# Block-diagonal Gram sums on PE column tiles, layer-2 LayerNorm moments moved to the vector engine, and reordered work around the gate-to-FFN boundary

A Trainium2 kernel in raw Bass, reviewed for correctness before it was run.

## The reference

~~~python
import numpy as np
import jax
import jax.numpy as jnp
def _softmax(x, axis=-1):
    return jax.nn.softmax(x, axis=axis)
def _gelu(x):
    return jax.nn.gelu(x, approximate=True)
def _silu(x):
    return jax.nn.silu(x)
def _sigmoid(x):
    return jax.nn.sigmoid(x)
def _layernorm(x, axis=-1, eps=1e-05):
    m = jnp.mean(x, axis=axis, keepdims=True)
    v = jnp.var(x, axis=axis, keepdims=True)
    return (x - m) / jnp.sqrt(v + eps)
def _scatter_add(tgt, idx, src, axis=0):
    return tgt.at[idx].add(src)
def _segment_sum(src, seg, n):
    return jax.ops.segment_sum(src, seg, n)
kernel_name = 'mk_macaron_d1_jaxref_r8_368061'
def setup_inputs(seed: int=0):
    np.random.seed(seed)
    _w = jnp.asarray
    def _L0_attn_setup():
        import jax, jax.numpy as jnp
        import numpy as np
        B, T, D = (8, 512, 128)
        def log_g(x):
            return jnp.where(x >= 0, jnp.log(jnp.maximum(x, 0) + 0.5), -jax.nn.softplus(-x))
        key = jax.random.key(seed)
        kx, kf, ki, kh = jax.random.split(key, 4)
        s = 1.0 / np.sqrt(D).astype(np.float32)
        return {'x': jax.random.normal(kx, (B, T, D), dtype=jnp.float32), 'Wf': jax.random.normal(kf, (D, D), dtype=jnp.float32) * s, 'Wi': jax.random.normal(ki, (D, D), dtype=jnp.float32) * s, 'Wh': jax.random.normal(kh, (D, D), dtype=jnp.float32) * s}
    _L0_attn_in = _L0_attn_setup()
    def _L0_ffn_setup():
        import jax, jax.numpy as jnp
        import numpy as np
        EPS = 1e-08
        def _ternary_linear(x, w):
            alpha = jnp.mean(jnp.abs(w))
            w_t = jnp.sign(w) * (jnp.abs(w) > 0.5 * alpha).astype(w.dtype)
            w_q = w + jax.lax.stop_gradient(w_t - w)
            d = x.shape[-1]
            rms = jnp.sqrt(jnp.sum(x * x, axis=-1, keepdims=True)) / jnp.sqrt(jnp.asarray(d, x.dtype))
            x_norm = x / (rms + EPS)
            return jnp.einsum('bsd,fd->bsf', x_norm, w_q)
        key = jax.random.key(seed)
        k1, k2, k3 = jax.random.split(key, 3)
        d_model, d_ff = (128, 512)
        B, S = (4, 512)
        x = jax.random.normal(k1, (B, S, d_model), dtype=jnp.float32)
        w_up = jax.random.normal(k2, (d_ff, d_model), dtype=jnp.float32) * 0.02
        w_down = jax.random.normal(k3, (d_model, d_ff), dtype=jnp.float32) * 0.02
        return {'x': x, 'w_up': w_up, 'w_down': w_down}
    _L0_ffn_in = _L0_ffn_setup()
    _d = {'L0_attn_x': _L0_attn_in['x'], 'L0_attn_Wf': _L0_attn_in['Wf'], 'L0_attn_Wi': _L0_attn_in['Wi'], 'L0_attn_Wh': _L0_attn_in['Wh'], 'L0_ffn_w_up': _L0_ffn_in['w_up'], 'L0_ffn_w_down': _L0_ffn_in['w_down']}
    _x0 = _d['L0_attn_x']
    _d['L0_attn_x'] = jax.random.normal(jax.random.fold_in(jax.random.key(seed), 1), (32, 256, 128), dtype=_x0.dtype)
    del _x0
    return _d
def reference(L0_attn_x, L0_attn_Wf, L0_attn_Wi, L0_attn_Wh, L0_ffn_w_up, L0_ffn_w_down):
    def _L0_attn_ref(x, Wf, Wi, Wh):
        import jax, jax.numpy as jnp
        import numpy as np
        B, T, D = (8, 512, 128)
        def log_g(x):
            return jnp.where(x >= 0, jnp.log(jnp.maximum(x, 0) + 0.5), -jax.nn.softplus(-x))
        log_f = jax.nn.log_sigmoid(jnp.einsum('btd,ed->bte', x, Wf))
        log_i = jax.nn.log_sigmoid(jnp.einsum('btd,ed->bte', x, Wi))
        log_tilde_h = log_g(jnp.einsum('btd,ed->bte', x, Wh))
        b, t, d = x.shape
        log_h0 = jnp.full((b, 1, d), jnp.log(jnp.float32(0.5)), dtype=x.dtype)
        log_values = jnp.concatenate([log_h0, log_i + log_tilde_h], axis=1)
        a_star = jnp.concatenate([jnp.zeros((b, 1, d), x.dtype), jnp.cumsum(log_f, axis=1)], axis=1)
        log_h0_plus_b_star = jax.lax.associative_scan(jnp.logaddexp, log_values - a_star, axis=1)
        log_h = a_star + log_h0_plus_b_star
        return jnp.exp(log_h)[:, 1:]
    def _L0_ffn_ref(x, w_up, w_down):
        import jax, jax.numpy as jnp
        import numpy as np
        EPS = 1e-08
        def _ternary_linear(x, w):
            alpha = jnp.mean(jnp.abs(w))
            w_t = jnp.sign(w) * (jnp.abs(w) > 0.5 * alpha).astype(w.dtype)
            w_q = w + jax.lax.stop_gradient(w_t - w)
            d = x.shape[-1]
            rms = jnp.sqrt(jnp.sum(x * x, axis=-1, keepdims=True)) / jnp.sqrt(jnp.asarray(d, x.dtype))
            x_norm = x / (rms + EPS)
            return jnp.einsum('bsd,fd->bsf', x_norm, w_q)
        h = jax.nn.gelu(_ternary_linear(x, w_up), approximate=False)
        return _ternary_linear(h, w_down)
    x = L0_attn_x
    x = x + 0.5 * _L0_ffn_ref(_layernorm(x, axis=-1), L0_ffn_w_up, L0_ffn_w_down)
    x = x + _L0_attn_ref(_layernorm(x, axis=-1), L0_attn_Wf, L0_attn_Wi, L0_attn_Wh)
    x = x + 0.5 * _L0_ffn_ref(_layernorm(x, axis=-1), L0_ffn_w_up, L0_ffn_w_down)
    return x
_drawn_inputs = setup_inputs
def setup_inputs(seed=0):
    import zlib
    import numpy as np
    out = dict(_drawn_inputs(seed))
    spreads = {}
    factors = {}
    for name, (base, spread) in spreads.items():
        noise = np.random.default_rng([zlib.crc32(name.encode()), seed]).standard_normal(out[name].shape)
        drawn = base * np.exp(spread * noise) if base else spread * noise
        out[name] = jnp.asarray(drawn.astype(out[name].dtype))
    for name, factor in factors.items():
        out[name] = (out[name] * factor).astype(out[name].dtype)
    return out
~~~

## The kernel before

This version passed the check below.

~~~python
from contextlib import ExitStack
import concourse.bass as bass
from concourse import mybir
F32 = mybir.dt.float32
F16 = mybir.dt.float16
BF16 = mybir.dt.bfloat16
ALU = mybir.AluOpType
ACT = mybir.ActivationFunctionType
AXIS = mybir.AxisListType
P = 128
TILES = 4
GT = TILES * P
LN_EPS = 1e-5
RMS_EPS = 1e-8
H_SPLIT = 256.0
XN_SPLIT = 4096.0
POOL_TILES = 2
OFF_DIAGONAL = -float(2 ** 60)
def build_macaron(nc, x_in, w_f, w_i, w_h, w_up, w_down, x_out):
    batch, seq, d = x_in.shape
    dff = w_up.shape[0]
    chunks = dff // P
    tiles = batch * seq // P
    groups = tiles // TILES
    assert d == P and chunks == 4 and GT % seq == 0 and groups % 2 == 0
    x_src = x_in.rearrange("b s d -> (b s) d").rearrange("(n p) d -> p n d", p=P)
    x_dst = x_out.rearrange("b s d -> (b s) d").rearrange("(n p) d -> p n d", p=P)
    with ExitStack() as ctx:
        def sb(name, shape, dt=F32):
            return ctx.enter_context(nc.sbuf_tensor(name, shape, dt))
        def sem(name):
            return ctx.enter_context(nc.semaphore(name))
        X = sb("X", [P, tiles, d])
        ident = sb("ident", [P, P])
        ident16 = sb("ident16", [P, P], BF16)
        off_diag = sb("off_diag", [P, TILES, P], BF16)
        ones = sb("ones", [P, P])
        half = sb("half", [P, 4 * TILES])
        minus_half = sb("minus_half", [P, TILES])
        up_raw = sb("up_raw", [P, chunks, d])
        down_raw = sb("down_raw", [P, dff])
        gate_raw = sb("gate_raw", [P, 3, d])
        below = sb("below", [P, dff])
        up_t = sb("up_t", [P, dff])
        down_t = sb("down_t", [P, dff])
        abs_sum = sb("abs_sum", [P, 2])
        limit = sb("limit", [P, 4])
        up_w = sb("up_w", [P, dff], F16)
        down_w = sb("down_w", [P, chunks, d], F16)
        gate_w = sb("gate_w", [P, 3, d])
        st = sb("st", [P, 3, 2, TILES, 6])
        mv = [sb(f"mv{l}", [P, tiles, 2]) for l in range(3)]
        neg_mean = [sb(f"neg_mean{l}", [P, tiles]) for l in range(3)]
        shift = sb("shift", [P, tiles])
        rstd = [sb(f"rstd{l}", [P, tiles]) for l in range(3)]
        var_eps = [sb(f"var_eps{l}", [P, 2, 4 * TILES]) for l in range(3)]
        root = [sb(f"root{l}", [P, 2, 4 * TILES]) for l in range(3)]
        den = [sb(f"den{l}", [P, 2, 2 * TILES]) for l in range(3)]
        xn = sb("xn", [P, 2, TILES, d])
        xt_hi = sb("xt_hi", [P, 2, GT], F16)
        xt_lo = sb("xt_lo", [P, 2, GT], F16)
        h_hi = sb("h_hi", [P, 2, chunks, GT], F16)
        h_lo = sb("h_lo", [P, 2, chunks, GT], F16)
        h_half = sb("h_half", [P, 2, chunks, GT], F16)
        square_junk = sb("square_junk", [P, 2, TILES, P], BF16)
        ssq = sb("ssq", [P, 2, TILES])
        rms = sb("rms", [P, 2, TILES])
        rms_den = sb("rms_den", [P, 2, TILES])
        y_scale = sb("y_scale", [P, 2, TILES])
        xt = sb("xt", [P, 2, GT])
        sig_h = sb("sig_h", [P, 2, GT])
        sig_i = sb("sig_i", [P, 2, GT])
        cand = sb("cand", [P, 2, GT])
        inject = sb("inject", [P, 2, GT])
        hidden = sb("hidden", [P, 2, GT])
        T = ctx.enter_context(nc.psum_tensor("T", [P, GT], F32))
        G = ctx.enter_context(nc.psum_tensor("G", [P, TILES, P], F32))
        U01 = ctx.enter_context(nc.psum_tensor("U01", [P, 2, GT], F32))
        U23 = ctx.enter_context(nc.psum_tensor("U23", [P, 2, GT], F32))
        Y = ctx.enter_context(nc.psum_tensor("Y", [P, 2, TILES, d], F32))
        U = [U01, U23]
        Z = [[U01[:, 0, :], U01[:, 1, :], U23[:, 0, :]],
             [U23[:, 1, :], Y[:, 0].rearrange("p t d -> p (t d)"), Y[:, 1].rearrange("p t d -> p (t d)")]]
        O = G
        x_loaded = [sem(f"x_loaded{g}") for g in range(groups)]
        x_stored = sem("x_stored")
        w_up_loaded, w_down_loaded, w_gate_loaded = sem("w_up_loaded"), sem("w_down_loaded"), sem("w_gate_loaded")
        consts_set, ident_zero = sem("consts_set"), sem("ident_zero")
        wsum_done, wtotal_done, limit_done = sem("wsum_done"), sem("wtotal_done"), sem("limit_done")
        below_done, ternary_done = sem("below_done"), sem("ternary_done")
        w_turned, w_taken = sem("w_turned"), sem("w_taken")
        stats_done = [sem(f"stats_done{l}") for l in range(3)]
        mv_done = [sem(f"mv_done{l}") for l in range(3)]
        var_set = [sem(f"var_set{l}") for l in range(3)]
        root_done = [sem(f"root_done{l}") for l in range(3)]
        den_done = [sem(f"den_done{l}") for l in range(3)]
        rstd_done = [sem(f"rstd_done{l}") for l in range(3)]
        shift_done, xn_act_ready = sem("shift_done"), sem("xn_act_ready")
        xn_ready, xt_ready, xt_taken, hi_ready = sem("xn_ready"), sem("xt_ready"), sem("xt_taken"), sem("hi_ready")
        up_ready, gelu_done = sem("up_ready"), sem("gelu_done")
        h_hi_done, h_lo_done, h_half_done = sem("h_hi_done"), sem("h_lo_done"), sem("h_half_done")
        gram_done, ssq_done, rms_ready = sem("gram_done"), sem("ssq_done"), sem("rms_ready")
        rms_den_done, y_scale_done = sem("rms_den_done"), sem("y_scale_done")
        down_done, ffn_added = sem("down_done"), sem("ffn_added")
        gate_ready, sig_done, cand_done = sem("gate_ready"), sem("sig_done"), sem("cand_done")
        inject_done, scan_done = sem("inject_done"), sem("scan_done")
        turned_back, rnn_added = sem("turned_back"), sem("rnn_added")
        block = ctx.enter_context(nc.Block())
        def cols(g, n=TILES):
            return slice(g * TILES, g * TILES + n)
        def links(l):
            return [(l, g, 1) for g in range(groups if l == 1 else 4)] + \
                   [(l, g, 2) for g in range(groups if l == 1 else 4, groups, 2)]
        def link_of(l, g):
            return next(i for i, (_, first, n) in enumerate(links(l)) if first <= g < first + n)
        def by_both(n):
            return groups + 2 <= n < 2 * groups
        def of_ffn(F):
            return F % groups
        @block.sync
        def _(sp):
            for g in range(groups):
                if g == 2:
                    sp.wait_ge(w_up_loaded, 16)
                    sp.wait_ge(w_down_loaded, 16)
                sp.dma_start(X[:, cols(g), :], x_src[:, cols(g), :]).then_inc(x_loaded[g], 16)
            for g in range(groups):
                sp.wait_ge(ffn_added, groups + g + 1)
                sp.dma_start(x_dst[:, cols(g), :], X[:, cols(g), :]).then_inc(x_stored, 16)
            sp.wait_ge(x_stored, 16 * groups)
        @block.gpsimd
        def _(pool):
            eng = nc.gpsimd
            eng.memset(ident[:], 0.0).then_inc(ident_zero, 1)
            eng.memset(ones[:], 1.0).then_inc(consts_set, 1)
            eng.memset(half[:], 0.5).then_inc(consts_set, 1)
            eng.memset(minus_half[:], -0.5).then_inc(consts_set, 1)
            pool.wait_ge(ident_zero, 1)
            eng.affine_select(out=ident[:], in_=ident[:], compare_op=ALU.not_equal, fill=1.0, base=0,
                              pattern=[[-1, P]], channel_multiplier=1).then_inc(consts_set, 1)
            def gram_constants():
                eng.memset(ident16[:], 0.0).then_inc(ident_zero, 1)
                eng.memset(off_diag[:], OFF_DIAGONAL).then_inc(ident_zero, 1)
                pool.wait_ge(ident_zero, 3)
                eng.affine_select(out=ident16[:], in_=ident16[:], compare_op=ALU.not_equal, fill=1.0, base=0,
                                  pattern=[[-1, P]], channel_multiplier=1).then_inc(consts_set, 1)
                eng.affine_select(out=off_diag[:], in_=off_diag[:], compare_op=ALU.not_equal, fill=0.0, base=0,
                                  pattern=[[0, TILES], [-1, P]], channel_multiplier=1).then_inc(consts_set, 1)
            def ln_roots(i, l, first, n):
                w, par, s = n * TILES, i % 2, XN_SPLIT ** -2
                var = mv[l][:, cols(first, w), 1]
                pool.wait_ge(mv_done[l], i + 1)
                eng.tensor_scalar(var_eps[l][:, par, 0:w], var, s * RMS_EPS ** 2, LN_EPS * s * RMS_EPS ** 2,
                                  ALU.mult, ALU.add).then_inc(var_set[l], 1)
                eng.tensor_scalar(var_eps[l][:, par, w:2 * w], var, s, 1.0, ALU.mult, ALU.mult).then_inc(var_set[l], 1)
                eng.tensor_scalar(neg_mean[l][:, cols(first, w)], mv[l][:, cols(first, w), 0], -1.0, 1.0,
                                  ALU.mult, ALU.mult).then_inc(var_set[l], 1)
                pool.wait_ge(var_set[l], 3 * (i + 1))
                eng.tensor_tensor(root[l][:, par, 0:2 * w], var_eps[l][:, par, 0:2 * w], half[:, 0:2 * w],
                                  ALU.pow).then_inc(root_done[l], 1)
                pool.wait_ge(root_done[l], i + 1)
                eng.tensor_tensor(den[l][:, par, 0:w], root[l][:, par, 0:w], root[l][:, par, w:2 * w],
                                  ALU.add).then_inc(den_done[l], 1)
            def rnn_scales(g):
                pool.wait_ge(var_set[1], 2 * (g + 1))
                eng.tensor_tensor(rstd[1][:, cols(g)], var_eps[1][:, g % 2, 0:TILES], minus_half[:],
                                  ALU.pow).then_inc(rstd_done[1], 1)
                pool.wait_ge(rstd_done[1], g + 1)
                eng.tensor_tensor(shift[:, cols(g)], neg_mean[1][:, cols(g)], rstd[1][:, cols(g)],
                                  ALU.mult).then_inc(shift_done, 1)
            def norm(n):
                l, g = divmod(n, groups)
                pool.wait_ge(rstd_done[l], link_of(l, g) + 1)
                if n >= 2:
                    pool.wait_ge(xt_ready, n - 1)
                for t in range(POOL_TILES if by_both(n) else TILES):
                    c = g * TILES + t
                    m = eng.tensor_scalar(xn[:, n % 2, t, :], X[:, c, :], neg_mean[l][:, c:c + 1], rstd[l][:, c:c + 1],
                                          ALU.add, ALU.mult)
                m.then_inc(xn_ready, 1)
            def rms_step(F):
                par = F % 2
                pool.wait_ge(ssq_done, F + 1)
                eng.tensor_tensor(rms[:, par, :], ssq[:, par, :], half[:, 0:TILES], ALU.pow).then_inc(rms_ready, 1)
                pool.wait_ge(rms_ready, F + 1)
                eng.tensor_scalar(rms_den[:, par, :], rms[:, par, :], 2.0 * (2.0 / dff) ** 0.5, 2.0 * H_SPLIT * RMS_EPS,
                                  ALU.mult, ALU.add).then_inc(rms_den_done, 1)
            def inject_step(g):
                pool.wait_ge(cand_done, g + 1)
                pool.wait_ge(sig_done, 3 * g + 2)
                if g >= 2:
                    pool.wait_ge(scan_done, g - 1)
                eng.tensor_tensor(inject[:, g % 2, :], sig_i[:, g % 2, :], cand[:, g % 2, :], ALU.mult).then_inc(inject_done, 1)
            gram_constants()
            ln_roots(0, *links(0)[0])
            norm(0)
            ln_roots(1, *links(0)[1])
            norm(1)
            ln_roots(2, *links(0)[2])
            for s in range(0, 3 * groups):
                k, r, q = s, s - groups, s - 2 * groups
                if s + 2 < 3 * groups:
                    norm(s + 2)
                if 0 <= r < groups:
                    inject_step(r)
                if 0 <= s - 13 < groups:
                    rnn_scales(s - 13)
                if k == 0:
                    ln_roots(3, *links(0)[3])
                if k + 4 < groups and k % 2 == 1:
                    ln_roots(link_of(0, k + 3), *links(0)[link_of(0, k + 3)])
                if 0 <= s - 28 < groups and (s < 32 or s % 2 == 0):
                    ln_roots(link_of(2, s - 28), *links(2)[link_of(2, s - 28)])
                if 0 <= k - 1 < groups:
                    rms_step(k - 1)
                if 0 <= q - 1 < groups:
                    rms_step(q - 1 + groups)
            rms_step(2 * groups - 1)
        @block.scalar
        def _(act):
            eng = nc.scalar
            eng.dma_start(up_raw[:], w_up.rearrange("(c p) d -> p c d", p=P)).then_inc(w_up_loaded, 16)
            eng.dma_start(down_raw[:], w_down).then_inc(w_down_loaded, 16)
            for n, w in enumerate((w_h, w_i, w_f)):
                eng.dma_start(gate_raw[:, n, :], w).then_inc(w_gate_loaded, 16)
            act.preload_act_table(ACT.Gelu)
            def high_part(F):
                n = F if F < groups else F + groups
                act.wait_ge(xt_ready, n + 1)
                if F >= 2:
                    act.wait_ge(up_ready, 2 * F - 2)
                eng.copy(xt_hi[:, F % 2, :], T[:]).then_inc(hi_ready, 1)
            def rnn_moments(g):
                act.wait_ge(mv_done[1], g + 1)
                if g >= 2:
                    act.wait_ge(rstd_done[1], g - 1)
                eng.activation(var_eps[1][:, g % 2, 0:TILES], mv[1][:, cols(g), 1], ACT.Copy, bias=LN_EPS).then_inc(var_set[1], 1)
                eng.mul(neg_mean[1][:, cols(g)], mv[1][:, cols(g), 0], -1.0).then_inc(var_set[1], 1)
            def norm_rest(n):
                g = n - groups
                act.wait_ge(shift_done, g + 1)
                act.wait_ge(xt_ready, n - 1)
                for t in range(POOL_TILES, TILES):
                    c = g * TILES + t
                    m = eng.activation(xn[:, n % 2, t, :], X[:, c, :], ACT.Identity, bias=shift[:, c:c + 1],
                                       scale=rstd[1][:, c:c + 1])
                m.then_inc(xn_act_ready, 1)
            def gelu(F, part):
                act.wait_ge(up_ready, 2 * F + part + 1)
                eng.activation(U[part][:], U[part][:], ACT.Gelu, scale=1.0 / XN_SPLIT).then_inc(gelu_done, 1)
            def h_high(F, part):
                act.wait_ge(gelu_done, 2 * F + part + 1)
                if F >= 2:
                    act.wait_ge(down_done, F - 1)
                eng.mul(h_hi[:, F % 2, 2 * part:2 * part + 2, :], U[part][:], H_SPLIT).then_inc(h_hi_done, 1)
            def copy_turned(g):
                act.wait_ge(xt_ready, groups + g + 1)
                if g >= 2:
                    act.wait_ge(gate_ready, 3 * (g - 1))
                eng.copy(xt[:, g % 2, :], T[:]).then_inc(xt_taken, 1)
            def gate(g, n):
                act.wait_ge(gate_ready, 3 * g + n + 1)
                if n == 1 and g >= 2:
                    act.wait_ge(inject_done, g - 1)
                out = (sig_h[:, g % 2, :], sig_i[:, g % 2, :], Z[g % 2][2])[n]
                eng.activation(out, Z[g % 2][n], ACT.Sigmoid).then_inc(sig_done, 1)
            def turned(n):
                if groups <= n < 2 * groups:
                    copy_turned(n - groups)
                elif n < 3 * groups:
                    high_part(n if n < groups else n - groups)
            def sum_squares(F):
                act.wait_ge(gram_done, F + 1)
                if F >= 2:
                    act.wait_ge(rms_ready, F - 1)
                for t in range(TILES):
                    m = eng.activation(square_junk[:, F % 2, t, :], G[:, t, :], ACT.Relu, accum_out=ssq[:, F % 2, t:t + 1])
                m.then_inc(ssq_done, 1)
            def ffn(F, n_next):
                gelu(F, 0)
                turned(n_next)
                h_high(F, 0)
                gelu(F, 1)
                h_high(F, 1)
                if F not in (0, groups):
                    sum_squares(F - 1)
            act.wait_ge(w_turned, 1)
            eng.copy(up_w[:], Y[:, 0].rearrange("p t d -> p (t d)")).then_inc(w_taken, 1)
            high_part(0)
            act.wait_ge(w_turned, 2)
            eng.copy(gate_w[:], G[:, 0:3, :]).then_inc(w_taken, 1)
            for k in range(groups):
                if k == 1:
                    act.wait_ge(w_turned, 3)
                    eng.copy(down_w[:], Y[:, 1]).then_inc(w_taken, 1)
                ffn(k, k + 1)
                if k >= 12:
                    rnn_moments(k - 12)
            act.preload_act_table(ACT.Sigmoid)
            for r in range(groups):
                if r + 1 < groups:
                    turned(groups + r + 1)
                for n in range(3):
                    gate(r, n)
                if r == 0:
                    sum_squares(groups - 1)
                if by_both(groups + r + 2):
                    norm_rest(groups + r + 2)
                if r + 4 < groups:
                    rnn_moments(r + 4)
            act.preload_act_table(ACT.Gelu)
            turned(2 * groups)
            for k in range(groups):
                ffn(groups + k, 2 * groups + k + 1)
            sum_squares(2 * groups - 1)
        @block.tensor
        def _(pe):
            pe.wait_ge(consts_set, 4)
            pe.wait_ge(wsum_done, 2)
            pe.matmul(G[:, 0, 0:2], ones[:], abs_sum[:], start=True, stop=True).then_inc(wtotal_done, 1)
            pe.wait_ge(ternary_done, 1)
            for c in range(chunks):
                m = pe.transpose(Y[:, 0, c, :], up_t[:, c * P:(c + 1) * P], ident[:])
            m.then_inc(w_turned, 1)
            def turn(n):
                pe.wait_ge(xn_ready, n + 1)
                if by_both(n):
                    pe.wait_ge(xn_act_ready, n - groups - 1)
                if n >= 1:
                    pe.wait_ge(xt_taken, n)
                for t in range(TILES):
                    m = pe.transpose(T[:, t * P:(t + 1) * P], xn[:, n % 2, t, :], ident[:])
                m.then_inc(xt_ready, 1)
            def up(F, part):
                n = F if F < groups else F + groups
                if part == 0:
                    pe.wait_ge(xt_taken, n + 1)
                if F == 0:
                    pe.wait_ge(w_taken, 1)
                elif F == groups:
                    pe.wait_ge(sig_done, 3 * groups - 4 + 2 * part)
                    pe.wait_ge(cand_done, groups - 1 + part)
                    pe.wait_ge(scan_done, groups - 1)
                else:
                    pe.wait_ge(h_lo_done, 2 * F + part - 1)
                for c in range(2):
                    f0 = (2 * part + c) * P
                    pe.matmul(U[part][:, c, :], up_w[:, f0:f0 + P], xt_hi[:, F % 2, :], start=True, stop=False)
                    m = pe.matmul(U[part][:, c, :], up_w[:, f0:f0 + P], xt_lo[:, F % 2, :], start=False, stop=True)
                m.then_inc(up_ready, 1)
            def gram(F):
                par = F % 2
                pe.wait_ge(h_lo_done, 2 * F + 2)
                pe.wait_ge(h_half_done, 2 * F + 2)
                if F == 0:
                    pe.wait_ge(consts_set, 6)
                    pe.wait_ge(w_taken, 2)
                elif F == groups:
                    pe.wait_ge(rnn_added, groups)
                if F >= 1:
                    pe.wait_ge(ssq_done, F)
                pe.matmul(G[:].rearrange("p t d -> p (t d)"), ident16[:], off_diag[:].rearrange("p t d -> p (t d)"),
                          start=True, stop=False)
                for t in range(TILES):
                    for c in range(chunks):
                        hi, half_, lo = (part[:, par, c, t * P:(t + 1) * P] for part in (h_hi, h_half, h_lo))
                        pe.matmul(G[:, t, :], hi, half_, start=False, stop=False)
                        m = pe.matmul(G[:, t, :], hi, lo, start=False, stop=(t == TILES - 1 and c == chunks - 1))
                m.then_inc(gram_done, 1)
            def down(F):
                par = F % 2
                if F == 0:
                    pe.wait_ge(w_taken, 3)
                if F >= 2:
                    pe.wait_ge(ffn_added, F - 1)
                for t in range(TILES):
                    for c in range(chunks):
                        for part in (h_hi, h_lo):
                            m = pe.matmul(Y[:, par, t, :], part[:, par, c, t * P:(t + 1) * P], down_w[:, c, :],
                                          start=(c == 0 and part is h_hi), stop=(c == chunks - 1 and part is h_lo))
                m.then_inc(down_done, 1)
            def gates(g):
                pe.wait_ge(xt_taken, groups + g + 1)
                if g >= 2:
                    pe.wait_ge(cand_done, g - 1)
                    pe.wait_ge(sig_done, 3 * (g - 1))
                    pe.wait_ge(scan_done, g - 1)
                elif g == 0:
                    pe.wait_ge(h_lo_done, 2 * groups)
                for n in range(3):
                    if g == 1 and n >= 1:
                        pe.wait_ge(ffn_added, groups - 2 + n)
                    pe.matmul(Z[g % 2][n], gate_w[:, n, :], xt[:, g % 2, :], start=True, stop=True).then_inc(gate_ready, 1)
            def turn_back(g):
                pe.wait_ge(scan_done, g + 1)
                if g == 0:
                    pe.wait_ge(ssq_done, groups)
                else:
                    pe.wait_ge(rnn_added, g)
                for t in range(TILES):
                    m = pe.transpose(O[:, t, :], hidden[:, g % 2, t * P:(t + 1) * P], ident[:])
                m.then_inc(turned_back, 1)
            turn(0)
            pe.wait_ge(w_gate_loaded, 48)
            pe.wait_ge(limit_done, 1)
            for n in range(3):
                m = pe.transpose(G[:, n, :], gate_raw[:, n, :], ident[:])
            m.then_inc(w_turned, 1)
            up(0, 0)
            turn(1)
            up(0, 1)
            pe.wait_ge(ternary_done, 2)
            for c in range(chunks):
                m = pe.transpose(Y[:, 1, c, :], down_t[:, c * P:(c + 1) * P], ident[:])
            m.then_inc(w_turned, 1)
            for k in range(1, groups):
                up(k, 0)
                turn(k + 1)
                up(k, 1)
                gram(k - 1)
                down(k - 1)
            for r in range(groups):
                turn(groups + r + 1)
                gates(r)
                if r >= 1:
                    turn_back(r - 1)
                if r == 0:
                    gram(groups - 1)
                    down(groups - 1)
            up(groups, 0)
            turn(2 * groups + 1)
            up(groups, 1)
            turn_back(groups - 1)
            for k in range(1, groups):
                up(groups + k, 0)
                if k + 1 < groups:
                    turn(2 * groups + k + 1)
                up(groups + k, 1)
                gram(groups + k - 1)
                down(groups + k - 1)
            gram(2 * groups - 1)
            down(2 * groups - 1)
        @block.vector
        def _(dve):
            vec = nc.vector
            def weight_sum(n):
                dve.wait_ge((w_up_loaded, w_down_loaded)[n], 16)
                vec.tensor_reduce(abs_sum[:, n:n + 1], down_raw[:] if n else up_raw[:].rearrange("p c d -> p (c d)"),
                                  AXIS.X, ALU.add, apply_absolute_value=True).then_inc(wsum_done, 1)
            def weight_limits():
                dve.wait_ge(wtotal_done, 1)
                for n in range(2):
                    for sign in range(2):
                        m = vec.tensor_scalar(limit[:, 2 * n + sign:2 * n + sign + 1], G[:, 0, n:n + 1],
                                              (0.5 if sign == 0 else -0.5) / (dff * d), None, ALU.mult)
                m.then_inc(limit_done, 1)
                dve.wait_ge(limit_done, 1)
            def ternary_below(n, raw):
                if n:
                    dve.wait_ge(ternary_done, n)
                vec.tensor_scalar(below[:], raw, limit[:, 2 * n + 1:2 * n + 2], None, ALU.is_lt).then_inc(below_done, 1)
            def ternary(n, raw, out):
                dve.wait_ge(below_done, n + 1)
                vec.scalar_tensor_tensor(out=out[:], in0=raw, scalar=limit[:, 2 * n:2 * n + 1], in1=below[:],
                                         op0=ALU.is_gt, op1=ALU.subtract).then_inc(ternary_done, 1)
            def stats(l, g):
                if l == 0:
                    dve.wait_ge(x_loaded[g], 16)
                elif l == 1:
                    dve.wait_ge(ffn_added, g + 1)
                else:
                    dve.wait_ge(rnn_added, g + 1)
                for t in range(TILES):
                    m = vec.bn_stats(st[:, l, g % 2, t, :], X[:, g * TILES + t, :])
                m.then_inc(stats_done[l], 1)
            def mean_var(l, g):
                dve.wait_ge(stats_done[l], g + 1)
                for t in range(TILES):
                    m = vec.bn_aggr(mv[l][:, g * TILES + t, :], st[:, l, g % 2, t, :])
                _, first, n = links(l)[link_of(l, g)]
                if g == first + n - 1:
                    m.then_inc(mv_done[l], 1)
            def scales(i, l, first, n):
                dve.wait_ge(den_done[l], i + 1)
                vec.reciprocal(rstd[l][:, cols(first, n * TILES)], den[l][:, i % 2, 0:n * TILES]).then_inc(rstd_done[l], 1)
            def low_part(F):
                dve.wait_ge(hi_ready, F + 1)
                vec.tensor_tensor(xt_lo[:, F % 2, :], T[:], xt_hi[:, F % 2, :], ALU.subtract).then_inc(xt_taken, 1)
            def h_low(F, part):
                dve.wait_ge(h_hi_done, 2 * F + part + 1)
                vec.scalar_tensor_tensor(out=h_lo[:, F % 2, 2 * part:2 * part + 2, :], in0=U[part][:], scalar=H_SPLIT,
                                         in1=h_hi[:, F % 2, 2 * part:2 * part + 2, :],
                                         op0=ALU.mult, op1=ALU.subtract).then_inc(h_lo_done, 1)
            def h_halves(F, part):
                dve.wait_ge(h_hi_done, 2 * F + part + 1)
                if F >= 2:
                    dve.wait_ge(gram_done, F - 1)
                vec.tensor_scalar(h_half[:, F % 2, 2 * part:2 * part + 2, :], h_hi[:, F % 2, 2 * part:2 * part + 2, :],
                                  0.5, None, ALU.mult).then_inc(h_half_done, 1)
            def scale_y(F):
                dve.wait_ge(rms_den_done, F + 1)
                vec.reciprocal(y_scale[:, F % 2, :], rms_den[:, F % 2, :]).then_inc(y_scale_done, 1)
            def add_ffn(F):
                dve.wait_ge(y_scale_done, F + 1)
                dve.wait_ge(down_done, F + 1)
                for t in range(TILES):
                    xt_ = X[:, of_ffn(F) * TILES + t, :]
                    m = vec.scalar_tensor_tensor(out=xt_, in0=Y[:, F % 2, t, :], scalar=y_scale[:, F % 2, t:t + 1], in1=xt_,
                                                 op0=ALU.mult, op1=ALU.add)
                m.then_inc(ffn_added, 1)
            def candidate(g):
                dve.wait_ge(sig_done, 3 * g + 1)
                if g >= 2:
                    dve.wait_ge(inject_done, g - 1)
                vec.scalar_tensor_tensor(out=cand[:, g % 2, :], in0=Z[g % 2][0], scalar=0.5, in1=sig_h[:, g % 2, :],
                                         op0=ALU.add, op1=ALU.max).then_inc(cand_done, 1)
            def scan(g):
                dve.wait_ge(inject_done, g + 1)
                dve.wait_ge(sig_done, 3 * g + 3)
                if g >= 2:
                    dve.wait_ge(turned_back, g - 1)
                for b in range(GT // seq):
                    part = slice(b * seq, (b + 1) * seq)
                    m = vec.tensor_tensor_scan(hidden[:, g % 2, part], Z[g % 2][2][:, part], inject[:, g % 2, part],
                                               0.5, ALU.mult, ALU.add)
                m.then_inc(scan_done, 1)
            def add_rnn(g):
                dve.wait_ge(turned_back, g + 1)
                vec.tensor_tensor(X[:, cols(g), :], O[:], X[:, cols(g), :], ALU.add).then_inc(rnn_added, 1)
            def finish_ffn(k, q):
                for j, E in ((k - 2, k - 2), (q - 2, groups + q - 2)):
                    if 0 <= j < groups:
                        scale_y(E)
                        add_ffn(E)
            stats(0, 0)
            mean_var(0, 0)
            weight_sum(0)
            weight_sum(1)
            weight_limits()
            ternary_below(0, up_raw[:].rearrange("p c d -> p (c d)"))
            scales(0, *links(0)[0])
            ternary(0, up_raw[:].rearrange("p c d -> p (c d)"), up_t)
            stats(0, 1)
            mean_var(0, 1)
            stats(0, 2)
            mean_var(0, 2)
            low_part(0)
            scales(1, *links(0)[1])
            ternary_below(1, down_raw[:])
            ternary(1, down_raw[:], down_t)
            stats(0, 3)
            mean_var(0, 3)
            scales(2, *links(0)[2])
            for s in range(0, 3 * groups + 2):
                k, r, q = s, s - groups, s - 2 * groups
                F = k if k < groups else groups + q
                in_ffn = 0 <= k < groups or 0 <= q < groups
                if k + 4 < groups:
                    stats(0, k + 4)
                    mean_var(0, k + 4)
                if 0 <= r - 1 < groups:
                    scan(r - 1)
                if not in_ffn:
                    finish_ffn(k, q)
                if 0 <= r < groups:
                    candidate(r)
                if 0 <= s - 24 < groups:
                    stats(2, s - 24)
                    mean_var(2, s - 24)
                if in_ffn:
                    if F + 1 not in (groups, 2 * groups):
                        low_part(F + 1)
                    finish_ffn(k, q)
                    h_low(F, 0)
                    h_halves(F, 0)
                if in_ffn:
                    h_low(F, 1)
                    h_halves(F, 1)
                if 0 <= s - 11 < groups:
                    stats(1, s - 11)
                    mean_var(1, s - 11)
                if 0 <= r - 1 < groups:
                    add_rnn(r - 1)
                if r == groups - 1:
                    low_part(groups)
                if k == 0:
                    scales(3, *links(0)[3])
                if k + 4 < groups and k % 2 == 1:
                    scales(link_of(0, k + 3), *links(0)[link_of(0, k + 3)])
                if 0 <= s - 28 < groups and (s < 32 or s % 2 == 0):
                    scales(link_of(2, s - 28), *links(2)[link_of(2, s - 28)])
def kernel(**inputs):
    import numpy as np
    import concourse.bacc as bacc
    from concourse.bass_utils import run_bass_kernel_spmd as run
    names = ["L0_attn_x", "L0_attn_Wf", "L0_attn_Wi", "L0_attn_Wh", "L0_ffn_w_up", "L0_ffn_w_down"]
    nc = bacc.Bacc("TRN2", target_bir_lowering=False, num_devices=1)
    arrays, args = {}, []
    for name in names:
        a = np.ascontiguousarray(inputs[name])
        arrays[f"in_{name}"] = a
        args.append(nc.dram_tensor(f"in_{name}", a.shape, mybir.dt.from_np(a.dtype), kind="ExternalInput").ap())
    out = nc.dram_tensor("out_x", arrays["in_L0_attn_x"].shape, F32, kind="ExternalOutput").ap()
    build_macaron(nc, *args, out)
    return run(nc, [arrays], core_ids=[0]).results[0]["out_x"]
~~~

## The change

The sum of squares behind the second RMS norm needs only the diagonal of each Gram tile, so the change computes four 32×32 diagonal blocks per tile on PE column tiles and shrinks the mask to match. The first FFN forms hi·hi + hi·lo + lo·hi directly and skips the halved copy of `h_hi`; the second FFN keeps the halved form. The layer-2 variance and mean preparation moves from GpSimd to the vector engine. ScalarE's normalisation tiles are interleaved with the gates, and the first high/low split of the second FFN is issued earlier.

~~~diff
--- before.py
+++ after.py
@@ -14,8 +14,10 @@
 RMS_EPS = 1e-8
 H_SPLIT = 256.0
 XN_SPLIT = 4096.0
 POOL_TILES = 2
+COLS = 4
+SIDE = P // COLS
 OFF_DIAGONAL = -float(2 ** 60)
 def build_macaron(nc, x_in, w_f, w_i, w_h, w_up, w_down, x_out):
     batch, seq, d = x_in.shape
     dff = w_up.shape[0]
@@ -32,9 +34,9 @@
             return ctx.enter_context(nc.semaphore(name))
         X = sb("X", [P, tiles, d])
         ident = sb("ident", [P, P])
         ident16 = sb("ident16", [P, P], BF16)
-        off_diag = sb("off_diag", [P, TILES, P], BF16)
+        off_diag = sb("off_diag", [P, TILES, SIDE], BF16)
         ones = sb("ones", [P, P])
         half = sb("half", [P, 4 * TILES])
         minus_half = sb("minus_half", [P, TILES])
         up_raw = sb("up_raw", [P, chunks, d])
@@ -52,9 +54,9 @@
         mv = [sb(f"mv{l}", [P, tiles, 2]) for l in range(3)]
         neg_mean = [sb(f"neg_mean{l}", [P, tiles]) for l in range(3)]
         shift = sb("shift", [P, tiles])
         rstd = [sb(f"rstd{l}", [P, tiles]) for l in range(3)]
-        var_eps = [sb(f"var_eps{l}", [P, 2, 4 * TILES]) for l in range(3)]
+        var_eps = [sb(f"var_eps{l}", [P, groups if l == 2 else 2, 4 * TILES]) for l in range(3)]
         root = [sb(f"root{l}", [P, 2, 4 * TILES]) for l in range(3)]
         den = [sb(f"den{l}", [P, 2, 2 * TILES]) for l in range(3)]
         xn = sb("xn", [P, 2, TILES, d])
         xt_hi = sb("xt_hi", [P, 2, GT], F16)
@@ -86,8 +88,9 @@
         x_stored = sem("x_stored")
         w_up_loaded, w_down_loaded, w_gate_loaded = sem("w_up_loaded"), sem("w_down_loaded"), sem("w_gate_loaded")
         consts_set, ident_zero = sem("consts_set"), sem("ident_zero")
         wsum_done, wtotal_done, limit_done = sem("wsum_done"), sem("wtotal_done"), sem("limit_done")
+        mask_done = sem("mask_done")
         below_done, ternary_done = sem("below_done"), sem("ternary_done")
         w_turned, w_taken = sem("w_turned"), sem("w_taken")
         stats_done = [sem(f"stats_done{l}") for l in range(3)]
         mv_done = [sem(f"mv_done{l}") for l in range(3)]
@@ -143,21 +146,24 @@
                 eng.memset(off_diag[:], OFF_DIAGONAL).then_inc(ident_zero, 1)
                 pool.wait_ge(ident_zero, 3)
                 eng.affine_select(out=ident16[:], in_=ident16[:], compare_op=ALU.not_equal, fill=1.0, base=0,
                                   pattern=[[-1, P]], channel_multiplier=1).then_inc(consts_set, 1)
-                eng.affine_select(out=off_diag[:], in_=off_diag[:], compare_op=ALU.not_equal, fill=0.0, base=0,
-                                  pattern=[[0, TILES], [-1, P]], channel_multiplier=1).then_inc(consts_set, 1)
+                for n in range(COLS):
+                    eng.affine_select(out=off_diag[:], in_=off_diag[:], compare_op=ALU.not_equal, fill=0.0, base=-n * SIDE,
+                                      pattern=[[0, TILES], [-1, SIDE]], channel_multiplier=1).then_inc(mask_done, 1)
+                    pool.wait_ge(mask_done, n + 1)
             def ln_roots(i, l, first, n):
                 w, par, s = n * TILES, i % 2, XN_SPLIT ** -2
                 var = mv[l][:, cols(first, w), 1]
-                pool.wait_ge(mv_done[l], i + 1)
-                eng.tensor_scalar(var_eps[l][:, par, 0:w], var, s * RMS_EPS ** 2, LN_EPS * s * RMS_EPS ** 2,
-                                  ALU.mult, ALU.add).then_inc(var_set[l], 1)
-                eng.tensor_scalar(var_eps[l][:, par, w:2 * w], var, s, 1.0, ALU.mult, ALU.mult).then_inc(var_set[l], 1)
-                eng.tensor_scalar(neg_mean[l][:, cols(first, w)], mv[l][:, cols(first, w), 0], -1.0, 1.0,
-                                  ALU.mult, ALU.mult).then_inc(var_set[l], 1)
+                if l == 0:
+                    pool.wait_ge(mv_done[l], i + 1)
+                    eng.tensor_scalar(var_eps[l][:, par, 0:w], var, s * RMS_EPS ** 2, LN_EPS * s * RMS_EPS ** 2,
+                                      ALU.mult, ALU.add).then_inc(var_set[l], 1)
+                    eng.tensor_scalar(var_eps[l][:, par, w:2 * w], var, s, 1.0, ALU.mult, ALU.mult).then_inc(var_set[l], 1)
+                    eng.tensor_scalar(neg_mean[l][:, cols(first, w)], mv[l][:, cols(first, w), 0], -1.0, 1.0,
+                                      ALU.mult, ALU.mult).then_inc(var_set[l], 1)
                 pool.wait_ge(var_set[l], 3 * (i + 1))
-                eng.tensor_tensor(root[l][:, par, 0:2 * w], var_eps[l][:, par, 0:2 * w], half[:, 0:2 * w],
+                eng.tensor_tensor(root[l][:, par, 0:2 * w], var_eps[l][:, i if l == 2 else par, 0:2 * w], half[:, 0:2 * w],
                                   ALU.pow).then_inc(root_done[l], 1)
                 pool.wait_ge(root_done[l], i + 1)
                 eng.tensor_tensor(den[l][:, par, 0:w], root[l][:, par, 0:w], root[l][:, par, w:2 * w],
                                   ALU.add).then_inc(den_done[l], 1)
@@ -182,9 +188,9 @@
                 par = F % 2
                 pool.wait_ge(ssq_done, F + 1)
                 eng.tensor_tensor(rms[:, par, :], ssq[:, par, :], half[:, 0:TILES], ALU.pow).then_inc(rms_ready, 1)
                 pool.wait_ge(rms_ready, F + 1)
-                eng.tensor_scalar(rms_den[:, par, :], rms[:, par, :], 2.0 * (2.0 / dff) ** 0.5, 2.0 * H_SPLIT * RMS_EPS,
+                eng.tensor_scalar(rms_den[:, par, :], rms[:, par, :], 2.0 * ((1.0 if F < groups else 2.0) / dff) ** 0.5, 2.0 * H_SPLIT * RMS_EPS,
                                   ALU.mult, ALU.add).then_inc(rms_den_done, 1)
             def inject_step(g):
                 pool.wait_ge(cand_done, g + 1)
                 pool.wait_ge(sig_done, 3 * g + 2)
@@ -235,17 +241,15 @@
                 if g >= 2:
                     act.wait_ge(rstd_done[1], g - 1)
                 eng.activation(var_eps[1][:, g % 2, 0:TILES], mv[1][:, cols(g), 1], ACT.Copy, bias=LN_EPS).then_inc(var_set[1], 1)
                 eng.mul(neg_mean[1][:, cols(g)], mv[1][:, cols(g), 0], -1.0).then_inc(var_set[1], 1)
-            def norm_rest(n):
+            def norm_tile(n, t):
                 g = n - groups
                 act.wait_ge(shift_done, g + 1)
                 act.wait_ge(xt_ready, n - 1)
-                for t in range(POOL_TILES, TILES):
-                    c = g * TILES + t
-                    m = eng.activation(xn[:, n % 2, t, :], X[:, c, :], ACT.Identity, bias=shift[:, c:c + 1],
-                                       scale=rstd[1][:, c:c + 1])
-                m.then_inc(xn_act_ready, 1)
+                c = g * TILES + t
+                eng.activation(xn[:, n % 2, t, :], X[:, c, :], ACT.Identity, bias=shift[:, c:c + 1],
+                               scale=rstd[1][:, c:c + 1]).then_inc(xn_act_ready, 1)
             def gelu(F, part):
                 act.wait_ge(up_ready, 2 * F + part + 1)
                 eng.activation(U[part][:], U[part][:], ACT.Gelu, scale=1.0 / XN_SPLIT).then_inc(gelu_done, 1)
             def h_high(F, part):
@@ -273,9 +277,9 @@
                 act.wait_ge(gram_done, F + 1)
                 if F >= 2:
                     act.wait_ge(rms_ready, F - 1)
                 for t in range(TILES):
-                    m = eng.activation(square_junk[:, F % 2, t, :], G[:, t, :], ACT.Relu, accum_out=ssq[:, F % 2, t:t + 1])
+                    m = eng.activation(square_junk[:, F % 2, t, 0:SIDE], G[:, t, 0:SIDE], ACT.Relu, accum_out=ssq[:, F % 2, t:t + 1])
                 m.then_inc(ssq_done, 1)
             def ffn(F, n_next):
                 gelu(F, 0)
                 turned(n_next)
@@ -297,20 +301,21 @@
                 if k >= 12:
                     rnn_moments(k - 12)
             act.preload_act_table(ACT.Sigmoid)
             for r in range(groups):
-                if r + 1 < groups:
-                    turned(groups + r + 1)
-                for n in range(3):
-                    gate(r, n)
+                turned(groups + r + 1)
+                gate(r, 0)
+                if by_both(groups + r + 2):
+                    norm_tile(groups + r + 2, 2)
+                gate(r, 1)
+                if by_both(groups + r + 2):
+                    norm_tile(groups + r + 2, 3)
+                gate(r, 2)
                 if r == 0:
                     sum_squares(groups - 1)
-                if by_both(groups + r + 2):
-                    norm_rest(groups + r + 2)
                 if r + 4 < groups:
                     rnn_moments(r + 4)
             act.preload_act_table(ACT.Gelu)
-            turned(2 * groups)
             for k in range(groups):
                 ffn(groups + k, 2 * groups + k + 1)
             sum_squares(2 * groups - 1)
         @block.tensor
@@ -324,9 +329,9 @@
             m.then_inc(w_turned, 1)
             def turn(n):
                 pe.wait_ge(xn_ready, n + 1)
                 if by_both(n):
-                    pe.wait_ge(xn_act_ready, n - groups - 1)
+                    pe.wait_ge(xn_act_ready, 2 * (n - groups - 1))
                 if n >= 1:
                     pe.wait_ge(xt_taken, n)
                 for t in range(TILES):
                     m = pe.transpose(T[:, t * P:(t + 1) * P], xn[:, n % 2, t, :], ident[:])
@@ -339,9 +344,10 @@
                     pe.wait_ge(w_taken, 1)
                 elif F == groups:
                     pe.wait_ge(sig_done, 3 * groups - 4 + 2 * part)
                     pe.wait_ge(cand_done, groups - 1 + part)
-                    pe.wait_ge(scan_done, groups - 1)
+                    if part == 1:
+                        pe.wait_ge(scan_done, groups - 1)
                 else:
                     pe.wait_ge(h_lo_done, 2 * F + part - 1)
                 for c in range(2):
                     f0 = (2 * part + c) * P
@@ -350,23 +356,29 @@
                 m.then_inc(up_ready, 1)
             def gram(F):
                 par = F % 2
                 pe.wait_ge(h_lo_done, 2 * F + 2)
-                pe.wait_ge(h_half_done, 2 * F + 2)
+                if F >= groups:
+                    pe.wait_ge(h_half_done, 2 * (F - groups) + 2)
                 if F == 0:
-                    pe.wait_ge(consts_set, 6)
+                    pe.wait_ge(consts_set, 5)
+                    pe.wait_ge(mask_done, COLS)
                     pe.wait_ge(w_taken, 2)
                 elif F == groups:
                     pe.wait_ge(rnn_added, groups)
                 if F >= 1:
                     pe.wait_ge(ssq_done, F)
-                pe.matmul(G[:].rearrange("p t d -> p (t d)"), ident16[:], off_diag[:].rearrange("p t d -> p (t d)"),
-                          start=True, stop=False)
+                for n in range(COLS):
+                    pe.matmul(G[n * SIDE:(n + 1) * SIDE, :, 0:SIDE], ident16[:, n * SIDE:(n + 1) * SIDE], off_diag[:],
+                              start=True, stop=False, tile_position=(0, n * SIDE))
                 for t in range(TILES):
                     for c in range(chunks):
-                        hi, half_, lo = (part[:, par, c, t * P:(t + 1) * P] for part in (h_hi, h_half, h_lo))
-                        pe.matmul(G[:, t, :], hi, half_, start=False, stop=False)
-                        m = pe.matmul(G[:, t, :], hi, lo, start=False, stop=(t == TILES - 1 and c == chunks - 1))
+                        last = t == TILES - 1 and c == chunks - 1
+                        for left, right in ((h_hi, h_hi), (h_hi, h_lo), (h_lo, h_hi)) if F < groups else ((h_hi, h_half), (h_hi, h_lo)):
+                            for n in range(COLS):
+                                i = slice(t * P + n * SIDE, t * P + (n + 1) * SIDE)
+                                m = pe.matmul(G[n * SIDE:(n + 1) * SIDE, t, 0:SIDE], left[:, par, c, i], right[:, par, c, i],
+                                              start=False, stop=last and (left is h_lo if F < groups else right is h_lo), tile_position=(0, n * SIDE))
                 m.then_inc(gram_done, 1)
             def down(F):
                 par = F % 2
                 if F == 0:
@@ -479,8 +491,16 @@
                     m = vec.bn_aggr(mv[l][:, g * TILES + t, :], st[:, l, g % 2, t, :])
                 _, first, n = links(l)[link_of(l, g)]
                 if g == first + n - 1:
                     m.then_inc(mv_done[l], 1)
+            def last_moments(i, first, n):
+                w, s = n * TILES, XN_SPLIT ** -2
+                mean, var = mv[2][:, cols(first, w), 0], mv[2][:, cols(first, w), 1]
+                dve.wait_ge(mv_done[2], i + 1)
+                vec.tensor_scalar(var_eps[2][:, i, 0:w], var, s * RMS_EPS ** 2, LN_EPS * s * RMS_EPS ** 2,
+                                  ALU.mult, ALU.add).then_inc(var_set[2], 1)
+                vec.tensor_scalar(var_eps[2][:, i, w:2 * w], var, s, None, ALU.mult).then_inc(var_set[2], 1)
+                vec.tensor_scalar(neg_mean[2][:, cols(first, w)], mean, -1.0, None, ALU.mult).then_inc(var_set[2], 1)
             def scales(i, l, first, n):
                 dve.wait_ge(den_done[l], i + 1)
                 vec.reciprocal(rstd[l][:, cols(first, n * TILES)], den[l][:, i % 2, 0:n * TILES]).then_inc(rstd_done[l], 1)
             def low_part(F):
@@ -491,10 +511,12 @@
                 vec.scalar_tensor_tensor(out=h_lo[:, F % 2, 2 * part:2 * part + 2, :], in0=U[part][:], scalar=H_SPLIT,
                                          in1=h_hi[:, F % 2, 2 * part:2 * part + 2, :],
                                          op0=ALU.mult, op1=ALU.subtract).then_inc(h_lo_done, 1)
             def h_halves(F, part):
+                if F < groups:
+                    return
                 dve.wait_ge(h_hi_done, 2 * F + part + 1)
-                if F >= 2:
+                if F >= groups + 2:
                     dve.wait_ge(gram_done, F - 1)
                 vec.tensor_scalar(h_half[:, F % 2, 2 * part:2 * part + 2, :], h_hi[:, F % 2, 2 * part:2 * part + 2, :],
                                   0.5, None, ALU.mult).then_inc(h_half_done, 1)
             def scale_y(F):
@@ -563,27 +585,29 @@
                 if not in_ffn:
                     finish_ffn(k, q)
                 if 0 <= r < groups:
                     candidate(r)
+                if r == groups - 1:
+                    low_part(groups)
                 if 0 <= s - 24 < groups:
                     stats(2, s - 24)
                     mean_var(2, s - 24)
+                    i = link_of(2, s - 24)
+                    if sum(links(2)[i][1:]) == s - 24 + 1:
+                        last_moments(i, *links(2)[i][1:])
                 if in_ffn:
                     if F + 1 not in (groups, 2 * groups):
                         low_part(F + 1)
-                    finish_ffn(k, q)
                     h_low(F, 0)
                     h_halves(F, 0)
-                if in_ffn:
+                    finish_ffn(k, q)
                     h_low(F, 1)
                     h_halves(F, 1)
                 if 0 <= s - 11 < groups:
                     stats(1, s - 11)
                     mean_var(1, s - 11)
                 if 0 <= r - 1 < groups:
                     add_rnn(r - 1)
-                if r == groups - 1:
-                    low_part(groups)
                 if k == 0:
                     scales(3, *links(0)[3])
                 if k + 4 < groups and k % 2 == 1:
                     scales(link_of(0, k + 3), *links(0)[link_of(0, k + 3)])
~~~

## The check

The check is the build for the chip, then a run in the instruction-level simulator with its race detector on. The run must end, and the outputs must be finite and agree with the reference within bounds. The ways it can end:

A. it passes
B. a data race: two accesses to the same memory (SBUF, PSUM or DRAM) that nothing orders, a PSUM bank conflict among them
C. a semaphore race: a wait that different increments can meet, or an increment or clear that is not ordered with a wait and can change what the wait sees
D. deadlock or hang: instructions wait on each other for ever, whether the build finds the cycle, the simulator stops, or the run times out
E. NaN or inf turns up in an output or on the way
F. wrong values: finite, but they differ from the reference by more than the check allows
G. a read of memory that was never written or still holds another tile's data, or an access out of bounds
H. the build refuses the kernel: no space, an operand or instruction that the hardware rules do not allow, or a check of the builder such as low-precision accumulation
I. the chip stops the program with an error

## The review, before the run

Numbers used: groups = 16, TILES = 4, COLS = 4, SIDE = 32.

**Gram in PSUM (least trusted).** Four mask matmuls with `start=True` write `G[n*SIDE:(n+1)*SIDE, :, 0:SIDE]`, all in one bank. By the Trainium skill's PSUM page, the clear covers the bank times the written quadrants. Block n therefore does not clear block n−1, and each mask sets the bits of its own 4×32 columns. Every later `start=False` matmul hits exactly those columns and quadrants, always from the same column tile. K is 128 with row position 0, and the column position equals the output's start partition (0/32/64/96). The remaining risk is a builder objection to `tile_position`.

**Mask.** `base=-n * SIDE` zeroes p − 32n − j = 0, so `off_diag[p,t,j]` is zero only where p % 32 = j. Each in-place pass waits on `mask_done`. PE waits `consts_set` 5 and `mask_done` 4, and exactly 5 and 4 increments exist.

**Sum.** Row 32n+m of tile t keeps column m, which is token 32n+m, the row `ssq` needs. Off-diagonals stay near −2^60 and Relu drops them. `G[:, t, 0:SIDE]` is fully written and the other columns are not read. First FFN: full sum with factor 1/dff. Second FFN: half sum with 2/dff. These match by F.

**`h_half`.** Increments start at F = 16, two per F, and `gram` waits `2*(F-16)+2`. The slot is reused from F = 18 behind `gram_done` F−1 = 17, which is gram(16). `h_hi` and `h_lo` reuse still goes through `down_done`, and `down` follows `gram` on PE.

**Layer-2 moments.** There are 10 links (4 single, 6 double). `sum(links(2)[i][1:]) == s - 24 + 1` fires once per link, after its `mv_done` increment. `var_eps[2]` has 16 slots indexed by i, so none is reused. `var_set[2]` gets 3 increments per link, all from DVE. Link 4 is produced at s = 29 and used at s = 32; link 9 at 39 and 42. `neg_mean[2]` reaches Pool through `var_set` and `rstd_done`. Pool's rewrite of `den[2]` at link i+2 still follows `norm(32+…)`, which waits for the earlier `scales`.

**ScalarE interleave.** `norm_tile` increments `xn_act_ready` twice for n = 18..31, and `turn(n)` waits `2*(n-17)`: 2 at n = 18, 28 at n = 31, total 28. `norm_tile(18+r)` needs `shift_done` r+3 from Pool step 15+r. That step needs only inject r−1, hence gates of r−1, so placing it before `gate(r,1)` closes no cycle. Its `xt_ready` n−1 protects the xn slot.

**Boundary.** At r = 15 `turned(32)` becomes `high_part(16)`, waiting `xt_ready` 33. `turn(32)` needs `xt_taken` 32 (copy_turned(15), ACT r = 14) and `norm(32)` (Pool s = 30, needing DVE `scales` at s = 28). All precede gate(15,0). DVE at s = 31 runs scan(14), candidate(15), low_part(16); `hi_ready` 17 comes before `sig_done` 46. The DVE increment 33 of `xt_taken` cannot overtake ACT's 32, since it follows turn(32).

**`up(16, part)`.** Part 0 writes U01: gate(14,0) and gate(14,1) give `sig_done` 44, and candidate(14) gives `cand_done` 15. The scan reads U23[0], so only part 1 needs `scan_done` 15, together with 46 and 16. `xt_taken` 33 also implies scan(14).

**`finish_ffn` moved.** h_low(k,0) already depends on `down_done` k−1 through h_high, so down(k−2) is complete. `rms_den` k−2 comes from ACT ffn(k−1). `down(k-1)` needs only add_ffn(k−3), which runs at s = k−1. At s = 32, add_rnn(15) needs turn_back(15), and no PE work before that waits on h_low(16).

**Other.** SBUF grows by under 1 KiB. The f16 range of 256·h is unchanged.

A 83, B 4, C 2, D 3, E 1, F 2, G 1, H 4, I 0.

Forecast: A

## The result

The version passed the check. It also gave the right result on a Trainium2 chip.

## An earlier try

An earlier version of this change deadlocked:

~~~text
DeadlockException: Deadlock detected!
simulate(): machine quiescent with 17 timeline(s) still parked — deadlock:
  core 0 I-1320: parked on SemWait { wait: SyncWait { sync_type: semaphore, id: 134, ant_name: Some("mv_done1"), wait_mode: sem_ge_imm, wait_value: Some(16), wait_reg: None }, receive_overhead_ns: 4 }
  core 0 I-525: parked on SemWait { wait: SyncWait { sync_type: semaphore, id: 168, ant_name: Some("cand_done"), wait_mode: sem_ge_imm, wait_value: Some(12), wait_reg: None }, receive_overhead_ns: 8 }
  core 0 I-5896: parked on SemWait { wait: SyncWait { sync_type: semaphore, id: 170, ant_name: Some("scan_done"), wait_mode: sem_ge_imm, wait_value: Some(11), wait_reg: None }, receive_overhead_ns: 12 }
  core 0 I-71: parked on SemWait { wait: SyncWait { sync_type: semaphore, id: 165, ant_name: Some("ffn_added"), wait_mode: sem_ge_imm, wait_value: Some(17), wait_reg: None }, receive_overhead_ns: 0 }
  core 0 I-9654: parked on SemWait { wait: SyncWait { sync_type: semaphore, id: 141, ant_name: Some("root_done2"), wait_mode: sem_ge_imm, wait_value: Some(1), wait_reg: None }, receive_overhead_ns: 7 }
[cut]
~~~

From that version to this one:

~~~diff
--- before.py
+++ after.py
@@ -55,7 +55,7 @@
         neg_mean = [sb(f"neg_mean{l}", [P, tiles]) for l in range(3)]
         shift = sb("shift", [P, tiles])
         rstd = [sb(f"rstd{l}", [P, tiles]) for l in range(3)]
-        var_eps = [sb(f"var_eps{l}", [P, 2, 4 * TILES]) for l in range(3)]
+        var_eps = [sb(f"var_eps{l}", [P, groups if l == 2 else 2, 4 * TILES]) for l in range(3)]
         root = [sb(f"root{l}", [P, 2, 4 * TILES]) for l in range(3)]
         den = [sb(f"den{l}", [P, 2, 2 * TILES]) for l in range(3)]
         xn = sb("xn", [P, 2, TILES, d])
@@ -162,7 +162,7 @@
                     eng.tensor_scalar(neg_mean[l][:, cols(first, w)], mv[l][:, cols(first, w), 0], -1.0, 1.0,
                                       ALU.mult, ALU.mult).then_inc(var_set[l], 1)
                 pool.wait_ge(var_set[l], 3 * (i + 1))
-                eng.tensor_tensor(root[l][:, par, 0:2 * w], var_eps[l][:, par, 0:2 * w], half[:, 0:2 * w],
+                eng.tensor_tensor(root[l][:, par, 0:2 * w], var_eps[l][:, i if l == 2 else par, 0:2 * w], half[:, 0:2 * w],
                                   ALU.pow).then_inc(root_done[l], 1)
                 pool.wait_ge(root_done[l], i + 1)
                 eng.tensor_tensor(den[l][:, par, 0:w], root[l][:, par, 0:w], root[l][:, par, w:2 * w],
@@ -493,14 +493,12 @@
                 if g == first + n - 1:
                     m.then_inc(mv_done[l], 1)
             def last_moments(i, first, n):
-                w, par, s = n * TILES, i % 2, XN_SPLIT ** -2
+                w, s = n * TILES, XN_SPLIT ** -2
                 mean, var = mv[2][:, cols(first, w), 0], mv[2][:, cols(first, w), 1]
                 dve.wait_ge(mv_done[2], i + 1)
-                if i >= 2:
-                    dve.wait_ge(root_done[2], i - 1)
-                vec.tensor_scalar(var_eps[2][:, par, 0:w], var, s * RMS_EPS ** 2, LN_EPS * s * RMS_EPS ** 2,
+                vec.tensor_scalar(var_eps[2][:, i, 0:w], var, s * RMS_EPS ** 2, LN_EPS * s * RMS_EPS ** 2,
                                   ALU.mult, ALU.add).then_inc(var_set[2], 1)
-                vec.tensor_scalar(var_eps[2][:, par, w:2 * w], var, s, None, ALU.mult).then_inc(var_set[2], 1)
+                vec.tensor_scalar(var_eps[2][:, i, w:2 * w], var, s, None, ALU.mult).then_inc(var_set[2], 1)
                 vec.tensor_scalar(neg_mean[2][:, cols(first, w)], mean, -1.0, None, ALU.mult).then_inc(var_set[2], 1)
             def scales(i, l, first, n):
                 dve.wait_ge(den_done[l], i + 1)
~~~

## Which parts matter

Each of these was run through the same check:

- the change without its part at lines 239 to 308 (from `def norm_rest(n):`) of the kernel before: read memory that it had not written, or went out of bounds ("RuntimeError: Attempt to read data for psum tensor G (id: 2) accessed memory that's partially uninitialized")

## Why

**Layer-2 moments.** The earlier try decides this place. There, `var_eps[2]` had two slots, and DVE guarded reuse with `if i >= 2:` / `dve.wait_ge(root_done[2], i - 1)`.

In DVE order, `last_moments` for links 0, 1, 2 and 3 runs in trips s = 24 to 27. In Pool order, the first `root_done[2]` increment is in `ln_roots` at s = 28. So at s = 26, link 2 made DVE wait for `root_done2` ≥ 1, an increment two Pool trips further on.

Pool could not reach it. `inject_step(11)` at s = 27 waits for `cand_done` 12, which DVE's `candidate(11)` gives at s = 27, after the parked wait. The other parked lines fit:
- `mv_done1` 16 comes from `mean_var(1, 15)`, later in DVE trip 26.
- `scan_done` 11 comes from `scan(10)` in DVE trip 27.
- `ffn_added` 17 is the first store's wait.

The passing version removes the wait and the need for it: `groups if l == 2 else 2` gives 16 slots and 10 links use them, indexed by `i`. Pool reads slot i after `pool.wait_ge(var_set[l], 3 * (i + 1))`, and DVE gives exactly three increments per link, in order. Dropping the wait while keeping two slots would let DVE overwrite links 0 and 1 before Pool's s = 28 read (not run).

**The narrow Gram.** The Gram matmuls now write only columns `0:SIDE` of each tile of G, and `sum_squares` reads `G[:, t, 0:SIDE]`. The run without the part from `def norm_rest(n):` keeps the full-width read and stopped on `psum tensor G`. Before the first `sum_squares`, G is also written by the `wtotal` matmul and by the gate transposes into `G[:, n, :]` for n = 0..2. Columns 32 to 127 of tile 3 therefore have no writer. That part also holds ScalarE's `xn_act_ready` edits, but the run stopped on G before any of them mattered, so it says nothing about those.

**Four `start=True` matmuls in one bank.** Each writes one 32-partition block, `G[n * SIDE:(n + 1) * SIDE, :, 0:SIDE]`. The Trainium skill's PSUM page puts the clear at bank × written quadrants, so no mask clears another's bits. A mask output that crossed a quadrant edge could break this (not run).

**Mask and factor.** The pass with `base=-n * SIDE` zeroes p − 32n = j, the diagonal of block n. The order is `mask_done` on Pool, then `pe.wait_ge(mask_done, COLS)`. The first FFN sums hi·hi + hi·lo + lo·hi, and its factor is `1.0`; the second keeps the half sum and `2.0`. Keeping `2.0` for both would make the first RMS about √2 times too large (not run).

**ScalarE tiles.** There are two increments per group against `2 * (n - groups - 1)`. Fourteen groups give 28, and the last wait, at n = 31, is for 28.

**Boundary.** `up(16, 0)` writes U01, whose last readers are `gate(14, 0)`, `gate(14, 1)` and `candidate(14)`; the waits for `sig_done` 44 and `cand_done` 15 cover them. `scan(14)` reads U23, so only part 1 waits for `scan_done`.

**Not settled.** The evidence does not isolate the reordering at the boundary, the new place of `finish_ffn`, the mask or the factor. They rest on the code and on the final pass.

## On a chip

A simulator pass alone leaves open whether silicon clears PSUM status bits per quadrant as the four masks need, and whether timing ever brings two engines to one bank and quadrant together in a way that the race detector missed. The skill's PSUM page supports the quadrant rule, and the result states that a Trainium2 run came out right. Nothing shown covers repeated runs or other timings.

## The review in hindsight

The forecast was right. The step that counted most is "`var_eps[2]` has 16 slots indexed by i, so none is reused", which is the point that separates this version from the deadlocked one. The link trips given there (29 and 32, 39 and 42) agree with the code. "`G[:, t, 0:SIDE]` is fully written and the other columns are not read" fits the run without that part, where a full-width read of G was refused; that the narrow read is fully written is shown by the final pass.

Two weaknesses remain. In the moments paragraph the review did not say that DVE writes four links (s = 24 to 27) before Pool's first read at s = 28. That distance is the reason two slots cannot serve.

In the ScalarE paragraph, "That step needs only inject r−1" is too strong. Pool step 15+r also runs `norm(17+r)`, and `rnn_scales` waits on `var_set[1]` from ScalarE's own `rnn_moments`. Those increments come earlier on ScalarE (for `rnn_moments(r+2)`, two trips earlier or in the first FFN loop), and `norm(17+r)` waits for `turn(15+r)`, which PE issues before `gates(r)`, so the conclusion stands.

## What to carry to other kernels

When a producer moves from the consumer's engine to another one, count in code order the most items it has written, at any point of the program, that the consumer has not yet read. With fewer slots than that, a reuse wait can park the producer ahead of work that the consumer itself needs. Give the buffer enough slots, or move the write later together with its wait; wherever a slot is still written twice, check that something orders the second write after the first item's read. When a matmul output is narrowed, narrow every reader of that output in the same change.
